# A change to a kernel

A Trainium2 kernel in Tile for eight cores. Each change is traced through the code before it is run; then its result is given, and at the end why.

## The inputs

From the reference program:

~~~python
kernel_name = 'mk_early_fusion_d1_tok_img1024_r4_d3165b'
~~~

The reference program's inputs, by name, type and shape, before any split over the cores:

~~~text
x: bfloat16 [8, 512, 256, 4]
txt: bfloat16 [8, 128, 256]
L0_tok_weight: bfloat16 [256, 4]
L0_tok_weighted_sum: bfloat16 [256, 256]
L0_attn_W_Q: bfloat16 [16, 64, 256]
L0_attn_b_Q: bfloat16 [16, 64]
L0_attn_W_K: bfloat16 [16, 64, 256]
L0_attn_b_K: bfloat16 [16, 64]
L0_attn_W_V: bfloat16 [16, 64, 256]
L0_attn_b_V: bfloat16 [16, 64]
L0_attn_W_O: bfloat16 [16, 256, 64]
L0_attn_b_O: bfloat16 [256]
L0_ffn_w_gate: bfloat16 [768, 256]
L0_ffn_w_up: bfloat16 [768, 256]
L0_ffn_w_down: bfloat16 [256, 768]
~~~

## The kernel

This version passes the check below.

~~~python
import concourse.bass as bass
import concourse.tile as tile
from concourse import mybir
from concourse.masks import make_identity
from concourse.libnrt import PhysicalAddress, get_dma_mask_from_physical, logical_to_physical_core_id
FP = mybir.dt.float32
BF = mybir.dt.bfloat16
I16 = mybir.dt.int16
U16 = mybir.dt.uint16
I8 = mybir.dt.int8
ALU = mybir.AluOpType
AF = mybir.ActivationFunctionType
AX = mybir.AxisListType
GROUPS = [list(range(8))]
T = 640
NT = 5
NH = 16
def input_shard_spec():
    m = ("core_a", "core_b", "hbm")
    return {"x": (m, None, None, None), "txt": (m, None, None)}
def kernel(tc, ins, outs):
    nc = tc.nc
    out = outs[0]
    from contextlib import ExitStack
    with ExitStack() as es:
        const = es.enter_context(tc.sbuf_pool(name="const", bufs=1))
        big = es.enter_context(tc.sbuf_pool(name="big", bufs=1))
        work = es.enter_context(tc.sbuf_pool(name="work", bufs=2))
        small = es.enter_context(tc.sbuf_pool(name="small", bufs=2))
        ps = es.enter_context(tc.psum_pool(name="ps", bufs=1))
        def psb(dt, name, shape):
            return ps.tile(shape, dt, name=name, tag="sc", bufs=2)
        def pss(dt, name, shape):
            return ps.tile(shape, dt, name=name, tag="acc", bufs=4)
        es.enter_context(tc.manual_schedule(engines={mybir.EngineType.PE, mybir.EngineType.Activation, mybir.EngineType.DVE, mybir.EngineType.Pool}))
        ws = const.tile([128, 2, 256], BF, name="ws")
        wt4 = const.tile([128, 2, 4], BF, name="wt4")
        xs = big.tile([128, 4, 1024], BF, name="xs", tag="t_xs")
        tx = const.tile([128, 256], BF, name="tx")
        wq = big.tile([128, 8, 256], BF, name="wq", tag="t_a")
        wk = big.tile([128, 8, 256], BF, name="wk", tag="t_b")
        wv = big.tile([128, 8, 256], BF, name="wv", tag="t_c")
        wo = big.tile([128, 2, 1024], BF, name="wo", tag="t_d")
        wg = big.tile([128, 6, 256], BF, name="wg")
        wu = big.tile([128, 6, 256], BF, name="wu")
        wd = big.tile([128, 2, 768], BF, name="wd")
        bqk = const.tile([16, 128], BF, name="bqk")
        bv = const.tile([128, 1024], BF, name="bv")
        bo = const.tile([128, 256], BF, name="bo")
        hkd = lambda a: a.rearrange("(j t) k d -> (t k) j d", t=2)
        xv = ins["x"].rearrange("b (p n) i d -> p (b n) (i d)", n=4)
        warm = const.tile([128, 512], BF, name="warm")
        nc.vector.memset(warm[:], 0.0)
        wp = ps.tile([128, 512], FP, name="warmp", tag="acc", bufs=4)
        for i in range(7):
            nc.tensor.matmul(wp[:], lhsT=warm[:, 0:128], rhs=warm[:], start=True, stop=True)
        wact = const.tile([1, 1], BF, name="wact")
        nc.scalar.activation(out=wact[:], in_=warm[0:1, 0:1], func=AF.Exp)
        nc.sync.dma_start(out=xs[:, 0, :], in_=xv[:, 0, :])
        nc.sync.dma_start(out=ws[:], in_=ins["L0_tok_weighted_sum"].rearrange("(c p) i -> p c i", p=128))
        nc.scalar.dma_start(out=wt4[:], in_=ins["L0_tok_weight"].rearrange("(c p) d -> p c d", p=128))
        nc.scalar.dma_start(out=tx[:], in_=ins["txt"].rearrange("b p d -> p (b d)"))
        for n in range(1, 4):
            nc.sync.dma_start(out=xs[:, n, :], in_=xv[:, n, :])
        nc.sync.dma_start(out=wq[:], in_=hkd(ins["L0_attn_W_Q"]))
        nc.sync.dma_start(out=wk[:], in_=hkd(ins["L0_attn_W_K"]))
        nc.gpsimd.dma_start(out=bqk[0:8, :], in_=ins["L0_attn_b_Q"].rearrange("(j t) k -> j (t k)", t=2))
        nc.gpsimd.dma_start(out=bqk[8:16, :], in_=ins["L0_attn_b_K"].rearrange("(j t) k -> j (t k)", t=2))
        nc.sync.dma_start(out=wv[:], in_=hkd(ins["L0_attn_W_V"]))
        nc.sync.dma_start(
            out=bv[:], in_=ins["L0_attn_b_V"].rearrange("h k -> (h k)").partition_broadcast(128))
        nc.sync.dma_start(out=wg[:], in_=ins["L0_ffn_w_gate"].rearrange("(c p) h -> p c h", p=128))
        nc.sync.dma_start(out=wu[:], in_=ins["L0_ffn_w_up"].rearrange("(c p) h -> p c h", p=128))
        wov = ins["L0_attn_W_O"].rearrange("h (c p) k -> p c h k", p=128)
        for c in range(2):
            nc.sync.dma_start(
                out=wo[:, c, :].rearrange("p (h k) -> p h k", h=16), in_=wov[:, c])
        nc.sync.dma_start(out=bo[:], in_=ins["L0_attn_b_O"][:].partition_broadcast(128))
        nc.sync.dma_start(out=wd[:], in_=ins["L0_ffn_w_down"].rearrange("(c p) i -> p c i", p=128))
        ident = const.tile([128, 128], BF, name="ident")
        make_identity(nc, ident[:])
        identf = const.tile([128, 128], FP, name="identf")
        nc.gpsimd.tensor_copy(out=identf[:], in_=ident[:])
        ones1 = const.tile([1, 128], FP, name="ones1")
        nc.gpsimd.memset(ones1[:], 1.0)
        mhalf = const.tile([128, 1], FP, name="mhalf")
        nc.gpsimd.memset(mhalf[:], -0.5)
        def copy(eng, out, in_):
            if eng == "act":
                nc.scalar.activation(out=out, in_=in_, func=AF.Copy)
            else:
                nc.vector.tensor_copy(out=out, in_=in_)
        def tr8(dst, srcs, eng, big_slot=True):
            n = len(srcs)
            p = psb(BF, "tr", [128, n * 128]) if big_slot else pss(BF, "tr", [128, n * 128])
            for i, b in enumerate(srcs):
                nc.tensor.transpose(p[:, i * 128:(i + 1) * 128], b, ident[:])
            copy(eng, dst, p[:])
        wc = big.tile([128, 2, 256, 4], BF, name="wc", tag="t_wc")
        wt4f = const.tile([128, 2, 4], FP, name="wt4f")
        nc.vector.tensor_copy(out=wt4f[:], in_=wt4[:])
        for c, d in ((0, 0), (0, 1), (0, 2), (0, 3), (1, 0)):
            nc.vector.tensor_scalar(out=wc[:, c, :, d], in0=ws[:, c, :], scalar1=wt4f[:, c, d:d + 1],
                                    scalar2=None, op0=ALU.mult)
        for c, d in ((1, 1), (1, 2), (1, 3)):
            nc.scalar.activation(out=wc[:, c, :, d], in_=ws[:, c, :], func=AF.Copy, scale=wt4f[:, c, d:d + 1])
        wcf = wc[:].rearrange("p c i d -> p c (i d)")
        wcT = big.tile([128, 8, 256], BF, name="wcT")
        h = big.tile([128, NT, 256], FP, name="h")
        xnT = big.tile([128, 2, T], BF, name="xnT", tag="t_xnT")
        lns = {}
        def ln_a(key, src):
            st = small.tile([128, 6], FP, name="st")
            nc.vector.bn_stats(out=st[:], in_=src)
            mv = small.tile([128, 2], FP, name="mv", bufs=3)
            nc.vector.bn_aggr(out=mv[:], in_=st[:])
            rs = small.tile([128, 1], FP, name="rs", bufs=3)
            ve = small.tile([128, 1], FP, name="ve")
            nc.vector.tensor_scalar(out=ve[:], in0=mv[:, 1:2], scalar1=1e-5, scalar2=None, op0=ALU.add)
            nc.gpsimd.tensor_tensor(out=rs[:], in0=ve[:], in1=mhalf[:], op=ALU.pow)
            lns[key] = (mv, rs, src)
        def ln_b(key):
            mv, rs, src = lns.pop(key)
            xn = work.tile([128, 256], BF, name="xn", tag="xn", bufs=3)
            nc.vector.tensor_scalar(out=xn[:], in0=src, scalar1=mv[:, 0:1], scalar2=rs[:],
                                    op0=ALU.subtract, op1=ALU.mult)
            xns[key] = xn
        def xn_transpose(n, xn, dstT, eng):
            p = pss(BF, "xntr", [128, 256])
            for c in range(2):
                nc.tensor.transpose(p[:, c * 128:(c + 1) * 128], xn[:, c * 128:(c + 1) * 128], ident[:])
            copy(eng, dstT[:, :, n * 128:(n + 1) * 128], p[:].rearrange("p (c t) -> p c t", c=2))
        xT = big.tile([128, 4, 8, 128], BF, name="xT", tag="t_xT")
        xns = {}
        def x_tr(n, eng):
            tr8(xT[:, n].rearrange("p k t -> p (k t)"), [xs[:, n, k * 128:(k + 1) * 128] for k in range(8)], eng)
        def tok(n):
            p = pss(FP, "hp", [128, 256])
            for k in range(8):
                nc.tensor.matmul(p[:], lhsT=xT[:, n, k, :], rhs=wcT[:, k, :], start=(k == 0), stop=(k == 7))
            ln_a(n, p[:])
            nc.scalar.activation(out=h[:, n, :], in_=p[:], func=AF.Copy)
        wqT = big.tile([128, 8, 2, 128], BF, name="wqT")
        wkT = big.tile([128, 8, 2, 128], BF, name="wkT")
        wvT = big.tile([128, 2, 1024], BF, name="wvT")
        bqkT = const.tile([128, 16], FP, name="bqkT")
        def w_tr(wT, w, hf, eng, big_slot=True):
            tr8(wT[:, 4 * hf:4 * hf + 4].rearrange("p j c m -> p (j c m)"),
                [w[:, j, c * 128:(c + 1) * 128] for j in range(4 * hf, 4 * hf + 4) for c in range(2)], eng, big_slot)
        def wc_tr(hf, eng):
            tr8(wcT[:, 4 * hf:4 * hf + 4].rearrange("p k o -> p (k o)"),
                [wcf[:, c, k * 128:(k + 1) * 128] for k in range(4 * hf, 4 * hf + 4) for c in range(2)], eng)
        nc.gpsimd.tensor_copy(out=h[:, 4, :], in_=tx[:])
        x_tr(0, "act")
        x_tr(1, "dve")
        wc_tr(0, "dve")
        wc_tr(1, "act")
        ln_a(4, h[:, 4, :])
        tok(0)
        ln_b(4)
        x_tr(2, "dve")
        tok(1)
        ln_b(0)
        x_tr(3, "act")
        xn_transpose(4, xns[4], xnT, "act")
        tok(2)
        ln_b(1)
        tok(3)
        xn_transpose(0, xns[0], xnT, "act")
        ln_b(2)
        w_tr(wqT, wq, 0, "act")
        xn_transpose(1, xns[1], xnT, "act")
        ln_b(3)
        w_tr(wkT, wk, 0, "dve")
        pb = pss(BF, "pb", [128, 16])
        nc.tensor.transpose(pb[:], bqk[:], ident[0:16, 0:16])
        nc.vector.tensor_copy(out=bqkT[:], in_=pb[:])
        xn_transpose(2, xns[2], xnT, "act")
        xn_transpose(3, xns[3], xnT, "act")
        V = big.tile([128, NT, NH, 65], BF, name="V", tag="t_V")
        nc.gpsimd.memset(V[:, :, :, 64:65], 1.0)
        hs = (slice(0, 64), slice(64, 128))
        def v_tr(c):
            tr8(wvT[:, c, :], [wv[:, j, c * 128:(c + 1) * 128] for j in range(8)], "dve", big_slot=False)
        def vproj(half, s):
            p = pss(FP, "vp", [128, 512])
            for c in range(2):
                nc.tensor.matmul(p[:], lhsT=xnT[:, c, s * 128:(s + 1) * 128],
                                 rhs=wvT[:, c, half * 512:(half + 1) * 512], start=(c == 0), stop=(c == 1))
            nc.vector.tensor_tensor(
                out=V[:, s, half * 8:(half + 1) * 8, 0:64],
                in0=p[:].rearrange("p (h k) -> p h k", h=8),
                in1=bv[:, half * 512:(half + 1) * 512].rearrange("p (h k) -> p h k", h=8), op=ALU.add)
        QT, KT, pTs = {}, {}, {}
        def qk_chunks(j):
            QT[j] = work.tile([128, T], BF, name="QT")
            KT[j] = work.tile([128, T], BF, name="KT")
            res = []
            for i, (wT, t) in enumerate(((wkT, KT[j]), (wqT, QT[j]))):
                bcol = bqkT[:, (8 if i == 0 else 0) + j:(8 if i == 0 else 0) + j + 1]
                def f(wT=wT, t=t, bcol=bcol):
                    p = pss(FP, "qp", [128, 512])
                    for c in range(2):
                        nc.tensor.matmul(p[:], lhsT=wT[:, j, c, :], rhs=xnT[:, c, 0:512], start=(c == 0), stop=(c == 1))
                    if j == 0 and t is QT[j]:
                        nc.scalar.activation(out=t[:, 0:512], in_=p[:], func=AF.Identity, bias=bcol)
                    else:
                        nc.vector.tensor_scalar(out=t[:, 0:512], in0=p[:], scalar1=bcol, scalar2=None, op0=ALU.add)
                res.append((0.53, f))
            def rest():
                p = pss(FP, "qr", [128, 2, 128])
                for i, (wT, t) in enumerate(((wkT, KT[j]), (wqT, QT[j]))):
                    for c in range(2):
                        nc.tensor.matmul(p[:, i, :], lhsT=wT[:, j, c, :], rhs=xnT[:, c, 512:640], start=(c == 0), stop=(c == 1))
                for i, t in enumerate((KT[j], QT[j])):
                    nc.vector.tensor_scalar(out=t[:, 512:640], in0=p[:, i, :],
                                            scalar1=bqkT[:, (8 if i == 0 else 0) + j:(8 if i == 0 else 0) + j + 1],
                                            scalar2=None, op0=ALU.add)
            res.append((0.3, rest))
            return res
        def s_units(j):
            pT = pTs[j] = work.tile([128, NT, 2, T], BF, name="pT", tag="t_pT")
            res = []
            def main(s):
                p = psb(FP, "s", [128, 2, 512])
                for e in range(2):
                    nc.tensor.matmul(p[:, e, :], lhsT=KT[j][hs[e], s * 128:(s + 1) * 128], rhs=QT[j][hs[e], 0:512],
                                     start=True, stop=True)
                nc.scalar.activation(out=pT[:, s, :, 0:512], in_=p[:], func=AF.Exp, scale=0.125)
            def rem(a, b):
                p = psb(FP, "s", [128, 2, 512])
                for s in range(a, b):
                    for e in range(2):
                        nc.tensor.matmul(p[:, e, (s - a) * 128:(s - a + 1) * 128],
                                         lhsT=KT[j][hs[e], s * 128:(s + 1) * 128], rhs=QT[j][hs[e], 512:640],
                                         start=True, stop=True)
                nc.scalar.activation(
                    out=pT[:, a:b, :, 512:640].rearrange("p s e q -> p e s q"),
                    in_=p[:, :, 0:(b - a) * 128].rearrange("p e (s q) -> p e s q", s=b - a),
                    func=AF.Exp, scale=0.125)
            for s in range(NT):
                res.append(lambda s=s: main(s))
            res.append(lambda: rem(0, 4))
            def last():
                pp = []
                for e in range(2):
                    p = pss(FP, "s1", [128, 128])
                    nc.tensor.matmul(p[:], lhsT=KT[j][hs[e], 512:640], rhs=QT[j][hs[e], 512:640], start=True, stop=True)
                    pp.append(p)
                for e in range(2):
                    nc.scalar.activation(out=pT[:, 4, e, 512:640], in_=pp[e][:], func=AF.Exp, scale=0.125)
            res.append(last)
            return res
        rsum = const.tile([128, NH, NT], FP, name="rsum")
        ctxT = big.tile([128, 8, T], BF, name="ctxT", tag="t_ctxT")
        ctxs = {}
        def pv_chunks(j):
            ctxs[j] = work.tile([128, NT, 128], BF, name="ctx")
            res = []
            for e in range(2):
                hh = 2 * j + e
                box = {}
                for q in range(NT):
                    def f(q=q, e=e, hh=hh, box=box):
                        if q == 0:
                            box["p"] = pss(FP, "o", [128, NT, 65])
                        p = box["p"]
                        for s in range(NT):
                            nc.tensor.matmul(p[:, q, :], lhsT=pTs[j][:, s, e, q * 128:(q + 1) * 128], rhs=V[:, s, hh, :],
                                             start=(s == 0), stop=(s == NT - 1))
                        if q == NT - 1:
                            nc.vector.tensor_copy(out=rsum[:, hh, :].unsqueeze(2), in_=p[:, :, 64:65])
                            rc = small.tile([128, NT], FP, name="rc")
                            nc.vector.reciprocal(out=rc[:], in_=rsum[:, hh, :])
                            nc.vector.tensor_tensor(out=ctxs[j][:, :, e * 64:(e + 1) * 64], in0=p[:, :, 0:64],
                                                    in1=rc[:].unsqueeze(2).to_broadcast([128, NT, 64]), op=ALU.mult)
                    res.append((0.17, f))
            return res
        def ctx_tr(j):
            p = pss(BF, "ctr", [128, T])
            for n in range(NT):
                nc.tensor.transpose(p[:, n * 128:(n + 1) * 128], ctxs[j][:, n, :], ident[:])
            nc.vector.tensor_copy(out=ctxT[:, j, :], in_=p[:])
        wgT = big.tile([128, 2, 768], BF, name="wgT")
        wuT = big.tile([128, 2, 768], BF, name="wuT")
        wdT = big.tile([128, 6, 256], BF, name="wdT")
        woT = big.tile([128, 8, 256], BF, name="woT", tag="t_wc")
        dqs = {}
        def dq_views(w):
            return w[:].rearrange("p c i -> p (c i)").rearrange("p (n b) -> p n b", b=32)
        def dq_max(w, nm, part):
            f = dq_views(w)
            if part == 0:
                dqs[nm] = {"am": work.tile([128, 48], FP, name="am"), "rec": work.tile([128, 48], FP, name="rec")}
            am, rec = dqs[nm]["am"], dqs[nm]["rec"]
            b = slice(part * 16, part * 16 + 16)
            nc.vector.tensor_reduce(out=am[:, b], in_=f[:, b], axis=AX.X, op=ALU.max, apply_absolute_value=True)
        def dq_rec(w, nm):
            f = dq_views(w)
            am, rec = dqs[nm]["am"], dqs[nm]["rec"]
            nc.vector.tensor_scalar(out=am[:], in0=am[:], scalar1=1.0 / 7.0, scalar2=1e-12, op0=ALU.mult, op1=ALU.max)
            nc.vector.reciprocal(out=rec[:], in_=am[:])
            y = dqs[nm]["y"] = work.tile([128, 48, 32], FP, name="y", bufs=1)
            nc.gpsimd.tensor_tensor(out=y[:], in0=f, in1=rec[:].unsqueeze(2).to_broadcast([128, 48, 32]), op=ALU.mult)
        def dq_round(w, nm, part):
            f = dq_views(w)
            if part == 0:
                dqs[nm]["z"] = work.tile([128, 48, 32], I8, name="z", bufs=1)
            y, z, am = dqs[nm]["y"], dqs[nm]["z"], dqs[nm]["am"]
            b = slice(part * 24, part * 24 + 24)
            nc.vector.tensor_scalar(out=z[:, b], in0=y[:, b], scalar1=-8.0, scalar2=7.0, op0=ALU.max, op1=ALU.min)
            if part == 1:
                nc.gpsimd.tensor_tensor(out=f, in0=z[:], in1=am[:].unsqueeze(2).to_broadcast([128, 48, 32]), op=ALU.mult)
        def gu_tr(w, wT, c, eng):
            tr8(wT[:, c, :], [w[:, j, c * 128:(c + 1) * 128] for j in range(6)], eng, big_slot=False)
        def d_tr(hf, eng):
            tr8(wdT[:, 3 * hf:3 * hf + 3].rearrange("p c m -> p (c m)"),
                [wd[:, c, j * 128:(j + 1) * 128] for j in range(3 * hf, 3 * hf + 3) for c in range(2)], eng, big_slot=False)
        def o_tr(hf):
            tr8(woT[:, 4 * hf:4 * hf + 4].rearrange("p c m -> p (c m)"),
                [wo[:, c, j * 128:(j + 1) * 128] for j in range(4 * hf, 4 * hf + 4) for c in range(2)], "dve", big_slot=False)
        for _, f in qk_chunks(0):
            f()
        hb = h
        hhi = big.tile([128, NT, 256], BF, name="hhi")
        hlo = big.tile([128, NT, 256], BF, name="hlo")
        def residual():
            nc.gpsimd.tensor_tensor(out=hb[:], in0=h[:], in1=bo[:].unsqueeze(1).to_broadcast([128, NT, 256]), op=ALU.add)
            nc.gpsimd.tensor_copy(out=hhi[:], in_=hb[:])
            nc.gpsimd.tensor_tensor(out=hlo[:], in0=hb[:], in1=hhi[:], op=ALU.subtract)
        dqp = {"g": wg, "u": wu, "d": wd}
        dq = {"r": residual}
        for nm, w in dqp.items():
            for k in range(3):
                dq[nm + "m" + str(k)] = lambda w=w, nm=nm, k=k: dq_max(w, nm, k)
            dq[nm + "rec"] = lambda w=w, nm=nm: dq_rec(w, nm)
            for k in range(2):
                dq[nm + "r" + str(k)] = lambda w=w, nm=nm, k=k: dq_round(w, nm, k)
        side_of = {1: "r gm0 gm1 gm2", 2: "grec um0 um1", 3: "gr0 gr1 um2", 4: "urec dm0 dm1", 5: "ur0 ur1 dm2", 6: "drec", 7: "dr0 dr1"}
        for j in range(8):
            fill = []
            if j + 1 < 8:
                fill += qk_chunks(j + 1)
            if j == 0:
                fill += [(0.53, lambda: v_tr(0)), (0.53, lambda: v_tr(1))]
                fill += [(0.53, lambda s=s: vproj(0, s)) for s in range(NT)]
            if j == 1:
                fill += [(0.53, lambda: w_tr(wqT, wq, 1, "dve", False)), (0.53, lambda: w_tr(wkT, wk, 1, "dve", False))]
            if j >= 1:
                pvc = pv_chunks(j - 1)
                if j >= 2:
                    pvc.insert(5, (0.33, lambda j=j: ctx_tr(j - 2)))
                fill += pvc
            if j in (1, 2):
                fill += [(0.53, lambda s=s: vproj(1, s)) for s in ((0, 1, 2) if j == 1 else (3, 4))]
            if j == 7:
                fill += [(0.53, lambda: o_tr(0)), (0.53, lambda: o_tr(1)), (0.33, lambda: ctx_tr(6))]
            if j >= 1:
                ends = [i + 1 for i, (t, f) in enumerate(fill) if t == 0.17]
                at = sorted({ends[9], ends[4], 3 if j < 7 else 0}, reverse=True)
                mine = [dq[k] for k in side_of[j].split()]
                if j == 1:
                    fill.insert(at[0], (0.0, mine.pop()))
                for i, f in reversed(list(zip(reversed(at), mine))):
                    fill.insert(i, (0.0, f))
            units = s_units(j)
            batches = [units[0:2], units[2:4], units[4:7]]
            tot = sum(t for t, _ in fill)
            done = 0.0
            fi = 0
            for bi, b in enumerate(batches):
                for u in b:
                    u()
                goal = tot * (bi + 1) / 3
                while fi < len(fill) and (done < goal - 0.05 or bi == 2):
                    done += fill[fi][0]
                    fill[fi][1]()
                    fi += 1
        acc, wops = [], []
        for g in range(2):
            p = psb(FP, "wop", [128, 2, 512])
            wops.append(p)
            acc += [p[:, 0, 0:256], p[:, 1, 0:256]]
        acc.append(pss(FP, "wop4", [128, 256])[:])
        sigd = small.tile([1, 1], FP, name="sigd")
        nc.scalar.activation(out=sigd[:], in_=ones1[:, 0:1], func=AF.Sigmoid)
        def wo_part(n):
            nc.tensor.matmul(acc[n], lhsT=ident[:], rhs=hhi[:, n, :], start=True, stop=False)
            nc.tensor.matmul(acc[n], lhsT=ident[:], rhs=hlo[:, n, :], start=False, stop=False)
            for c in range(7):
                nc.tensor.matmul(acc[n], lhsT=ctxT[:, c, n * 128:(n + 1) * 128], rhs=woT[:, c, :], start=False, stop=False)
        onesc = const.tile([128, 1], BF, name="onesc")
        nc.gpsimd.memset(onesc[:], 1.0)
        clampd = small.tile([128, NH, NT], FP, name="clampd", bufs=1)
        bad = small.tile([128, NH * NT], BF, name="bad", bufs=1)
        flag = small.tile([1, 1], mybir.dt.int32, name="flag")
        def check(lo, hi):
            nc.vector.tensor_scalar(out=clampd[:, lo:hi], in0=rsum[:, lo:hi], scalar1=1e-20, scalar2=1e30, op0=ALU.max, op1=ALU.min)
            nc.vector.tensor_tensor(out=bad[:, lo * NT:hi * NT].rearrange("p (a b) -> p a b", b=NT), in0=clampd[:, lo:hi],
                                    in1=rsum[:, lo:hi], op=ALU.not_equal)
        wo_part(0)
        wo_part(1)
        check(0, 14)
        for _, f in pv_chunks(7):
            f()
        check(14, 16)
        slow_f = work.tile([128, 2, T], FP, name="slow_f", tag="t_pT")
        wo_part(2)
        pbad = pss(FP, "pbad", [1, NH * NT])
        nc.tensor.matmul(pbad[:], lhsT=onesc[:], rhs=bad[:], start=True, stop=True)
        nc.vector.tensor_reduce(out=flag[:], in_=pbad[:], axis=AX.X, op=ALU.max)
        wo_part(3)
        ctx_tr(7)
        wo_part(4)
        unsafe = nc.values_load(flag[:], min_val=0, max_val=128, skip_runtime_bounds_check_because="a count of at most 128 partitions")
        def slow_attention():
            pA, pB, pC = wops[0], wops[1], acc[4]
            fA = pA[:].rearrange("p a b -> p (a b)")
            fB = pB[:].rearrange("p a b -> p (a b)")
            slow_b = work.tile([128, 4, T], BF, name="slow_b", tag="t_pT")
            P, ctx = slow_f[:, 0], slow_f[:, 1]
            pt, Qs, Ks = slow_b[:, 0], slow_b[:, 1], (slow_b[:, 2], slow_b[:, 3])
            nc.vector.memset(slow_b[:, 2:4], 0.0)
            st = small.tile([128, 4], FP, name="slow_s")
            for n in range(NT):
                nc.tensor.matmul(acc[n], lhsT=ident[:], rhs=hhi[:, n, :], start=False, stop=True)
            with tc.For_i(0, 8, hint_engines=()) as j:
                for wT, dsts, col in ((wqT, [(Qs, slice(0, 128))], 0), (wkT, [(Ks[0], hs[0]), (Ks[1], hs[1])], 8)):
                    for a, b in ((0, 512), (512, T)):
                        for c in range(2):
                            nc.tensor.matmul(fA[:, a:b], lhsT=wT[:, bass.ds(j, 1), c, :].rearrange("p a m -> p (a m)"),
                                             rhs=xnT[:, c, a:b], start=(c == 0), stop=(c == 1))
                    for dst, rows in dsts:
                        nc.vector.tensor_scalar(out=dst[rows], in0=fA[rows, 0:T], scalar1=bqkT[rows, bass.ds(j + col, 1)],
                                                scalar2=None, op0=ALU.add)
                with tc.For_i(0, NT, hint_engines=()) as q:
                    for e in range(2):
                        for a, b in ((0, 512), (512, T)):
                            nc.tensor.matmul(fA[:, a:b], lhsT=Qs[:, bass.ds(q * 128, 128)], rhs=Ks[e][:, a:b], start=True, stop=True)
                        nc.vector.tensor_reduce(out=st[:, 2:3], in_=fA[:, 0:T], axis=AX.X, op=ALU.max)
                        nc.vector.tensor_scalar(out=st[:, 3:4], in0=st[:, 2:3], scalar1=-0.125, scalar2=None, op0=ALU.mult)
                        nc.scalar.activation(out=P, in_=fA[:, 0:T], func=AF.Exp, scale=0.125, bias=st[:, 3:4])
                        for s_ in range(NT):
                            nc.tensor.transpose(fB[:, s_ * 128:(s_ + 1) * 128], P[:, s_ * 128:(s_ + 1) * 128], identf[:])
                        nc.vector.tensor_copy(out=pt, in_=fB[:, 0:T])
                        for s_ in range(NT):
                            nc.tensor.matmul(pC[:, 0:65], lhsT=pt[:, s_ * 128:(s_ + 1) * 128],
                                             rhs=V[:, s_, bass.ds(j * 2 + e, 1), :].rearrange("p a m -> p (a m)"),
                                             start=(s_ == 0), stop=(s_ == NT - 1))
                        nc.vector.reciprocal(out=st[:, 0:1], in_=pC[:, 64:65])
                        nc.vector.tensor_scalar(out=ctx[:, bass.ds(q * 128 + e * 64, 64)], in0=pC[:, 0:64],
                                                scalar1=st[:, 0:1], scalar2=None, op0=ALU.mult)
                for n in range(NT):
                    nc.tensor.transpose(fB[:, n * 128:(n + 1) * 128], ctx[:, n * 128:(n + 1) * 128], identf[:])
                nc.vector.tensor_copy(out=ctxT[:, bass.ds(j, 1), :].rearrange("p a m -> p (a m)"), in_=fB[:, 0:T])
            for n in range(NT):
                nc.tensor.matmul(acc[n], lhsT=ident[:], rhs=hhi[:, n, :], start=True, stop=False)
                nc.tensor.matmul(acc[n], lhsT=ident[:], rhs=hlo[:, n, :], start=False, stop=False)
                for c in range(7):
                    nc.tensor.matmul(acc[n], lhsT=ctxT[:, c, n * 128:(n + 1) * 128], rhs=woT[:, c, :], start=False, stop=False)
        with tc.If(unsafe != 0, preferred_fallthrough_block=False):
            slow_attention()
        for n in range(NT):
            nc.tensor.matmul(acc[n], lhsT=ctxT[:, 7, n * 128:(n + 1) * 128], rhs=woT[:, 7, :], start=False, stop=True)
        h2 = big.tile([128, NT, 256], FP, name="h2")
        xn2T = big.tile([128, 2, T], BF, name="xn2T")
        pmx = small.tile([128, NT], FP, name="pmx")
        nmr = {}
        sts, mvs, ves, rss = {}, {}, {}, {}
        def l_a(n):
            sts[n] = small.tile([128, 6], FP, name="st2", bufs=NT)
            nc.vector.bn_stats(out=sts[n][:], in_=acc[n])
        def l_b(n):
            mvs[n] = small.tile([128, 2], FP, name="mv2", bufs=NT)
            nc.vector.bn_aggr(out=mvs[n][:], in_=sts[n][:])
        def l_c(n):
            ve = small.tile([128, 1], FP, name="ve2", bufs=NT)
            nc.vector.tensor_scalar(out=ve[:], in0=mvs[n][:, 1:2], scalar1=1e-5, scalar2=None, op0=ALU.add)
            rss[n] = small.tile([128, 1], FP, name="rs2", bufs=NT)
            nc.gpsimd.tensor_tensor(out=rss[n][:], in0=ve[:], in1=mhalf[:], op=ALU.pow)
        def l_d(n):
            nm = small.tile([128, 1], FP, name="nm2", bufs=NT)
            nc.vector.tensor_scalar(out=nm[:], in0=mvs[n][:, 0:1], scalar1=rss[n][:], scalar2=-1.0, op0=ALU.mult, op1=ALU.mult)
            xn = xns[n] = work.tile([128, 256], BF, name="xn", tag="xn", bufs=3)
            nc.scalar.activation(out=xn[:], in_=acc[n], func=AF.Identity, scale=rss[n][:], bias=nm[:])
            if n >= 1:
                l_t(n - 1)
        def l_t(n):
            xn_transpose(n, xns[n], xn2T, "act")
        def l_e(n):
            nc.vector.tensor_reduce(out=pmx[:, n:n + 1], in_=xns[n][:], axis=AX.X, op=ALU.max, apply_absolute_value=True)
        for step in "a0 a1 b0 a2 c0 b1 a3 c1 b2 d0 a4 c2 d1 b3 e0 c3 d2 b4 e1 c4 d3 e2 d4 e3 e4".split():
            {"a": l_a, "b": l_b, "c": l_c, "d": l_d, "e": l_e}[step[0]](int(step[1]))
        l_t(NT - 1)
        def after_ln2():
            for n in range(NT):
                nc.scalar.activation(out=h2[:, n, :], in_=acc[n], func=AF.Copy)
            for c in range(2):
                gu_tr(wg, wgT, c, "dve")
                gu_tr(wu, wuT, c, "act")
        def global_max(pms, name, fill=None):
            k = len(pms)
            p1 = pss(FP, "gm1", [1, k, 128])
            for i, pm in enumerate(pms):
                nc.tensor.transpose(p1[:, i, :], pm, identf[:])
            mine = small.tile([1, k], FP, name=name + "mine")
            nc.vector.tensor_reduce(out=mine[:], in_=p1[:], axis=AX.X, op=ALU.max)
            every = small.tile([1, 8, k], FP, name=name + "every")
            with tc.collective(replica_groups=GROUPS, shared_outs=[every[:]], sems=1) as cc:
                (recv,) = cc.sems
                inc = cc.remote_dma_broadcast_einops(every[:], mine[:], remote_sem=recv, repeat="R p f -> S p R f")
                cc.wait_inc(recv, inc, acquire=[every[:]])
            if fill is not None:
                fill()
            p2 = pss(FP, "gm2", [128, 8, k])
            nc.tensor.matmul(p2[:], lhsT=ones1[:], rhs=every[:], start=True, stop=True)
            g = small.tile([128, k], FP, name=name + "g")
            nc.vector.tensor_reduce(out=g[:], in_=p2[:].rearrange("p r f -> p f r"), axis=AX.X, op=ALU.max)
            return g
        def to_scale(g, name):
            sc = small.tile([128, 1], FP, name=name + "sc")
            nc.vector.tensor_scalar(out=sc[:], in0=g, scalar1=1.0 / 32767.0, scalar2=1e-12, op0=ALU.mult, op1=ALU.max)
            inv = small.tile([128, 1], FP, name=name + "inv")
            nc.vector.reciprocal(out=inv[:], in_=sc[:])
            return sc, inv
        def global_scale(pms, name, fill=None):
            return to_scale(global_max(pms, name, fill)[:], name)
        pmx1 = small.tile([128, 1], FP, name="pmx1")
        nc.vector.tensor_reduce(out=pmx1[:], in_=pmx[:], axis=AX.X, op=ALU.max)
        sx, ix = global_scale([pmx1[:]], "x", fill=after_ln2)
        xi = big.tile([128, 2, T], I16, name="xi", tag="t_xnT")
        xq = big.tile([128, 2, T], BF, name="xq")
        for hf in range(2):
            sl = slice(hf * 320, (hf + 1) * 320)
            nc.vector.tensor_scalar(out=xi[:, :, sl], in0=xn2T[:, :, sl], scalar1=ix[:], scalar2=None, op0=ALU.mult)
            nc.vector.tensor_scalar(out=xq[:, :, sl], in0=xi[:, :, sl], scalar1=sx[:], scalar2=None, op0=ALU.mult)
        ga = big.tile([128, 6, T], BF, name="ga", tag="t_xs")
        up = big.tile([128, 6, T], BF, name="up", tag="t_xT")
        def keep_warm(src, k):
            p = pss(FP, "kw", [128, 512])
            for _ in range(k):
                nc.tensor.matmul(p[:], lhsT=ident[:], rhs=src, start=True, stop=True)
        class AbsMax:
            def __init__(self, name):
                self.name, self.n = name, 0
                self.acc = small.tile([128, 6], FP, name=name + "acc")
            def add(self, t):
                nc.vector.tensor_reduce(out=self.acc[:, self.n:self.n + 1], in_=t, axis=AX.X, op=ALU.max,
                                        apply_absolute_value=True)
                self.n += 1
            def result(self, out):
                nc.vector.tensor_reduce(out=out, in_=self.acc[:], axis=AX.X, op=ALU.max)
        def proj(m, wT, dst):
            p = psb(FP, "gu", [128, 2, 512])
            for hf in range(2):
                for c in range(2):
                    nc.tensor.matmul(p[:, hf, 0:320], lhsT=wT[:, c, m * 128:(m + 1) * 128],
                                     rhs=xq[:, c, hf * 320:(hf + 1) * 320], start=(c == 0), stop=(c == 1))
            nc.scalar.activation(out=dst[:, m, :].rearrange("p (a b) -> p a b", a=2), in_=p[:, :, 0:320], func=AF.Copy)
        amg, amu, amo = AbsMax("g"), AbsMax("u"), AbsMax("o")
        gai = ga[:].bitcast(I16)
        mg = work.tile([128, T], I16, name="mg", bufs=1)
        mg2 = work.tile([128, T], I16, name="mg2", bufs=1)
        for m in range(6):
            proj(m, wgT, ga)
            amg.add(ga[:, m, :])
            if m in (1, 2, 3):
                nc.gpsimd.tensor_tensor(out=mg[:], in0=gai[:, 0, :] if m == 1 else mg[:], in1=gai[:, m, :], op=ALU.max)
        for m in range(3):
            proj(m, wuT, up)
        rg = small.tile([128, 1], FP, name="rg")
        amg.result(rg[:])
        pu = small.tile([128, 2], FP, name="pu")
        def ups():
            for m in range(3, 6):
                proj(m, wuT, up)
            for m in range(3):
                amu.add(up[:, m])
            nc.vector.tensor_tensor(out=mg2[:], in0=gai[:, 4, :], in1=gai[:, 5, :], op=ALU.max)
            nc.vector.tensor_tensor(out=mg2[:], in0=mg2[:], in1=mg[:], op=ALU.max)
        sg, ig = global_scale([rg[:]], "g", fill=ups)
        gi = work.tile([128, 6, T], I16, name="gi", tag="t_pT")
        ui = big.tile([128, 6, T], I16, name="ui")
        sig = work.tile([128, 6, T], BF, name="sig", tag="t_pT")
        sq = big.tile([128, 6, T], U16, name="sq", tag="t_ctxT")
        gs = big.tile([128, 6, T], BF, name="gs", tag="t_V")
        def st_gi(m, eng):
            if eng == "act":
                nc.scalar.activation(out=gi[:, m], in_=ga[:, m], func=AF.Copy, scale=ig[:])
            else:
                nc.vector.tensor_scalar(out=gi[:, m], in0=ga[:, m], scalar1=ig[:], scalar2=None, op0=ALU.mult)
        def st_sig(m):
            nc.scalar.activation(out=sig[:, m], in_=gi[:, m], func=AF.Sigmoid, scale=sg[:])
        def st_sq(m):
            nc.vector.tensor_scalar(out=sq[:, m], in0=sig[:, m], scalar1=65536.0, scalar2=65535.0, op0=ALU.mult, op1=ALU.min)
        def st_gs(m):
            nc.vector.tensor_tensor(out=gs[:, m], in0=gi[:, m], in1=sq[:, m], op=ALU.mult)
        st_gi(0, "dve")
        st_sig(0)
        st_gi(1, "act")
        st_sig(1)
        k2 = small.tile([128, 1], FP, name="k2")
        nc.vector.tensor_scalar(out=k2[:], in0=sg[:], scalar1=1.0 / 65536.0, scalar2=None, op0=ALU.mult)
        for m in range(3, 6):
            amu.add(up[:, m])
        nc.vector.tensor_tensor(out=mg2[:, 0:320], in0=mg2[:, 0:320], in1=mg2[:, 320:640], op=ALU.max)
        nc.vector.tensor_tensor(out=mg2[:, 0:160], in0=mg2[:, 0:160], in1=mg2[:, 160:320], op=ALU.max)
        amu.result(pu[:, 0:1])
        nc.vector.tensor_reduce(out=pu[:, 1:2], in_=mg2[:, 0:160].bitcast(BF), axis=AX.X, op=ALU.max)
        def stage2():
            d_tr(0, "act")
            for m in range(2, 6):
                st_gi(m, "act")
                st_sig(m)
                st_sq(m - 2)
                st_gs(m - 2)
            d_tr(1, "act")
        gu_max = global_max([pu[:, 0:1], pu[:, 1:2]], "u", fill=stage2)
        su, iu = to_scale(gu_max[:, 0:1], "u")
        tg = small.tile([128, 1], I16, name="tg")
        nc.vector.tensor_scalar(out=tg[:], in0=gu_max[:, 1:2], scalar1=ig[:], scalar2=None, op0=ALU.mult)
        tsg = small.tile([128, 1], BF, name="tsg")
        nc.scalar.activation(out=tsg[:], in_=tg[:], func=AF.Sigmoid, scale=sg[:])
        tq = small.tile([128, 1], U16, name="tq")
        nc.vector.tensor_scalar(out=tq[:], in0=tsg[:], scalar1=65536.0, scalar2=65535.0, op0=ALU.mult, op1=ALU.min)
        smax = small.tile([128, 1], FP, name="smax")
        tgs = small.tile([128, 1], BF, name="tgs")
        nc.vector.tensor_tensor(out=tgs[:], in0=tg[:], in1=tq[:], op=ALU.mult)
        nc.vector.tensor_tensor(out=smax[:], in0=tgs[:], in1=k2[:], op=ALU.mult)
        sure = small.tile([1, 1], mybir.dt.int32, name="sure")
        nc.vector.tensor_scalar(out=sure[:], in0=smax[0:1], scalar1=0.3, scalar2=None, op0=ALU.is_ge)
        s3 = small.tile([128, 1], FP, name="s3")
        i3 = small.tile([128, 1], FP, name="i3")
        f3 = small.tile([128, 1], FP, name="f3")
        f4 = small.tile([128, 1], FP, name="f4")
        def silu_scale():
            nc.vector.tensor_scalar(out=s3[:], in0=smax[:], scalar1=1.0 / 32767.0, scalar2=1e-12, op0=ALU.mult, op1=ALU.max)
            nc.vector.reciprocal(out=i3[:], in_=s3[:])
            nc.vector.tensor_tensor(out=f3[:], in0=i3[:], in1=k2[:], op=ALU.mult)
            nc.vector.tensor_tensor(out=f4[:], in0=s3[:], in1=su[:], op=ALU.mult)
        def st_ui(m, eng):
            if eng == "act":
                nc.scalar.activation(out=ui[:, m], in_=up[:, m], func=AF.Copy, scale=iu[:])
            else:
                nc.vector.tensor_scalar(out=ui[:, m], in0=up[:, m], scalar1=iu[:], scalar2=None, op0=ALU.mult)
        gq = big.tile([128, 6, T], I16, name="gq", tag="t_xs")
        op = big.tile([128, 6, T], BF, name="op", tag="t_xT")
        def st_gq(m, eng):
            if eng == "act":
                nc.scalar.activation(out=gq[:, m], in_=gs[:, m], func=AF.Copy, scale=f3[:])
            else:
                nc.vector.tensor_scalar(out=gq[:, m], in0=gs[:, m], scalar1=f3[:], scalar2=None, op0=ALU.mult)
        silu_scale()
        st_ui(0, "act")
        st_ui(1, "act")
        for m in (4, 5):
            st_sq(m)
            st_gs(m)
        sure_v = nc.values_load(sure[:], min_val=0, max_val=1, skip_runtime_bounds_check_because="the result of a comparison")
        with tc.If(sure_v == 0, preferred_fallthrough_block=False):
            ams = AbsMax("s")
            for m in range(6):
                ams.add(gs[:, m])
            ps_ = small.tile([128, 1], FP, name="ps_")
            ams.result(ps_[:])
            gmx = global_max([ps_[:]], "s")
            nc.vector.tensor_tensor(out=smax[:], in0=gmx[:], in1=k2[:], op=ALU.mult)
            silu_scale()
        st_ui(2, "act")
        for m in range(3, 6):
            st_ui(m, "act")
            st_gq(m, "act")
        for m in range(3):
            st_gq(m, "dve")
            nc.vector.tensor_tensor(out=op[:, m], in0=gq[:, m], in1=ui[:, m], op=ALU.mult)
            amo.add(op[:, m])
        for m in range(3, 6):
            nc.vector.tensor_tensor(out=op[:, m], in0=gq[:, m], in1=ui[:, m], op=ALU.mult)
            amo.add(op[:, m])
            if m == 4:
                keep_warm(op[:, 4, 0:512], 3)
        keep_warm(op[:, 5, 0:512], 1)
        po = small.tile([128, 1], FP, name="po")
        amo.result(po[:])
        go = global_max([po[:]], "o")
        s4 = small.tile([128, 1], FP, name="s4")
        nc.vector.tensor_scalar(out=s4[:], in0=go[:], scalar1=f4[:], scalar2=1.0 / 32767.0, op0=ALU.mult, op1=ALU.mult)
        nc.vector.tensor_scalar(out=s4[:], in0=s4[:], scalar1=1e-12, scalar2=None, op0=ALU.max)
        i4 = small.tile([128, 1], FP, name="i4")
        nc.vector.reciprocal(out=i4[:], in_=s4[:])
        f5 = small.tile([128, 1], FP, name="f5")
        nc.vector.tensor_tensor(out=f5[:], in0=i4[:], in1=f4[:], op=ALU.mult)
        keep_warm(op[:, 5, 0:512], 4)
        oi = big.tile([128, 6, T], I16, name="oi", tag="t_ctxT")
        oq = big.tile([128, 6, T], BF, name="oq", tag="t_V")
        every = work.tile([128, NT, 8, 256], BF, name="everyy", tag="t_evy", bufs=1)
        def quant(n):
            sl = slice(n * 128, (n + 1) * 128)
            nc.vector.tensor_scalar(out=oi[:, :, sl], in0=op[:, :, sl], scalar1=f5[:], scalar2=None, op0=ALU.mult)
            nc.vector.tensor_scalar(out=oq[:, :, sl], in0=oi[:, :, sl], scalar1=s4[:], scalar2=None, op0=ALU.mult)
        quant(0)
        quant(1)
        for n in range(NT):
            if n + 2 < NT:
                quant(n + 2)
            p = pss(FP, "dp", [128, 256])
            for m in range(6):
                nc.tensor.matmul(p[:], lhsT=oq[:, m, n * 128:(n + 1) * 128], rhs=wdT[:, m, :],
                                 start=(m == 0), stop=(m == 5))
            nc.vector.tensor_tensor(out=every[:, n, 0, :], in0=p[:], in1=h2[:, n, :], op=ALU.add)
        xo = out[:, 0:512, :].rearrange("b (p n) d -> p n b d", n=4)
        others = [every[:, n, r] for n in range(NT) for r in range(1, 8)]
        with tc.collective(replica_groups=GROUPS, shared_outs=others, sems=NT) as cc:
            for arm in tc.SwitchCoreId([mybir.EngineType.Pool, mybir.EngineType.SP], n=128):
                rank = arm.logical % 8
                phys = [logical_to_physical_core_id(arm.logical - rank + r, arm.node_id_4, trn_type="TRN2") for r in range(8)]
                masks = [get_dma_mask_from_physical(phys[r], phys[0]) for r in range(8)]
                if rank == 0:
                    cc.wait_entry_barrier(synchronizes=others)
                    for n in range(NT):
                        cc.wait_inc(cc.sems[n], sum(m.bit_count() for m in masks[1:]), acquire=[every[:, n, r] for r in range(1, 8)])
                        nc.sync.dma_start(out=xo[:, n] if n < 4 else out[:, 512:640, :].rearrange("b p d -> p b d"), in_=every[:, n])
                else:
                    pa = PhysicalAddress.from_phys(phys[0], node_id=arm.node_id_4)
                    for n in range(NT):
                        cc.remote_dma(every[:, n, rank], every[:, n, 0], remote_sem=cc.sems[n], pid=pa.pnc, routing_id=pa.rid,
                                      dma_engine_mask=masks[rank])
~~~

## The check

Each version is built for the chip and then run in the instruction-level simulator with its race detector on. The run must end, and the outputs must be finite and agree with the reference within bounds. A version can fail by a data race, a semaphore race, a deadlock, NaN or inf, wrong values, a read of memory that it has not written, or a refusal by the build. The simulator fills memory that was never written with NaN and refuses most reads of bytes that still belong to an earlier tile. Tile gives a tile its slot at its first write; tiles of one tag take their slots in the order in which the code first writes them, while other ready work may be reordered; a deadlock over slots is found when the kernel is built.

## Change 1, to the kernel above

~~~diff
--- before.py
+++ after.py
@@ -382,8 +382,6 @@
             wops.append(p)
             acc += [p[:, 0, 0:256], p[:, 1, 0:256]]
         acc.append(pss(FP, "wop4", [128, 256])[:])
-        sigd = small.tile([1, 1], FP, name="sigd")
-        nc.scalar.activation(out=sigd[:], in_=ones1[:, 0:1], func=AF.Sigmoid)
         def wo_part(n):
             nc.tensor.matmul(acc[n], lhsT=ident[:], rhs=hhi[:, n, :], start=True, stop=False)
             nc.tensor.matmul(acc[n], lhsT=ident[:], rhs=hlo[:, n, :], start=False, stop=False)
@@ -460,6 +458,8 @@
                     nc.tensor.matmul(acc[n], lhsT=ctxT[:, c, n * 128:(n + 1) * 128], rhs=woT[:, c, :], start=False, stop=False)
         with tc.If(unsafe != 0, preferred_fallthrough_block=False):
             slow_attention()
+        sigd = small.tile([1, 1], FP, name="sigd")
+        nc.scalar.activation(out=sigd[:], in_=ones1[:, 0:1], func=AF.Sigmoid)
         for n in range(NT):
             nc.tensor.matmul(acc[n], lhsT=ctxT[:, 7, n * 128:(n + 1) * 128], rhs=woT[:, 7, :], start=False, stop=True)
         h2 = big.tile([128, NT, 256], FP, name="h2")
@@ -498,6 +498,10 @@
             for c in range(2):
                 gu_tr(wg, wgT, c, "dve")
                 gu_tr(wu, wuT, c, "act")
+        def keep_warm(src, k):
+            p = pss(FP, "kw", [128, 512])
+            for _ in range(k):
+                nc.tensor.matmul(p[:], lhsT=ident[:], rhs=src, start=True, stop=True)
         def global_max(pms, name, fill=None):
             k = len(pms)
             p1 = pss(FP, "gm1", [1, k, 128])
@@ -528,6 +532,7 @@
         pmx1 = small.tile([128, 1], FP, name="pmx1")
         nc.vector.tensor_reduce(out=pmx1[:], in_=pmx[:], axis=AX.X, op=ALU.max)
         sx, ix = global_scale([pmx1[:]], "x", fill=after_ln2)
+        keep_warm(wgT[:, 0, 0:512], 3)
         xi = big.tile([128, 2, T], I16, name="xi", tag="t_xnT")
         xq = big.tile([128, 2, T], BF, name="xq")
         for hf in range(2):
@@ -536,10 +541,6 @@
             nc.vector.tensor_scalar(out=xq[:, :, sl], in0=xi[:, :, sl], scalar1=sx[:], scalar2=None, op0=ALU.mult)
         ga = big.tile([128, 6, T], BF, name="ga", tag="t_xs")
         up = big.tile([128, 6, T], BF, name="up", tag="t_xT")
-        def keep_warm(src, k):
-            p = pss(FP, "kw", [128, 512])
-            for _ in range(k):
-                nc.tensor.matmul(p[:], lhsT=ident[:], rhs=src, start=True, stop=True)
         class AbsMax:
             def __init__(self, name):
                 self.name, self.n = name, 0
@@ -566,18 +567,18 @@
             amg.add(ga[:, m, :])
             if m in (1, 2, 3):
                 nc.gpsimd.tensor_tensor(out=mg[:], in0=gai[:, 0, :] if m == 1 else mg[:], in1=gai[:, m, :], op=ALU.max)
-        for m in range(3):
+        for m in range(2):
             proj(m, wuT, up)
         rg = small.tile([128, 1], FP, name="rg")
         amg.result(rg[:])
         pu = small.tile([128, 2], FP, name="pu")
         def ups():
-            for m in range(3, 6):
+            for m in range(2, 6):
                 proj(m, wuT, up)
-            for m in range(3):
-                amu.add(up[:, m])
             nc.vector.tensor_tensor(out=mg2[:], in0=gai[:, 4, :], in1=gai[:, 5, :], op=ALU.max)
+            amu.add(up[:, 0])
             nc.vector.tensor_tensor(out=mg2[:], in0=mg2[:], in1=mg[:], op=ALU.max)
+            amu.add(up[:, 1])
         sg, ig = global_scale([rg[:]], "g", fill=ups)
         gi = work.tile([128, 6, T], I16, name="gi", tag="t_pT")
         ui = big.tile([128, 6, T], I16, name="ui")
@@ -597,38 +598,45 @@
             nc.vector.tensor_tensor(out=gs[:, m], in0=gi[:, m], in1=sq[:, m], op=ALU.mult)
         st_gi(0, "dve")
         st_sig(0)
-        st_gi(1, "act")
+        st_gi(1, "dve")
         st_sig(1)
+        gmx = small.tile([128, 1], FP, name="gmx")
+        tg = small.tile([128, 1], I16, name="tg")
+        tsg = small.tile([128, 1], BF, name="tsg")
+        tq = small.tile([128, 1], U16, name="tq")
+        nc.vector.tensor_tensor(out=mg2[:, 0:320], in0=mg2[:, 0:320], in1=mg2[:, 320:640], op=ALU.max)
         k2 = small.tile([128, 1], FP, name="k2")
         nc.vector.tensor_scalar(out=k2[:], in0=sg[:], scalar1=1.0 / 65536.0, scalar2=None, op0=ALU.mult)
-        for m in range(3, 6):
-            amu.add(up[:, m])
-        nc.vector.tensor_tensor(out=mg2[:, 0:320], in0=mg2[:, 0:320], in1=mg2[:, 320:640], op=ALU.max)
         nc.vector.tensor_tensor(out=mg2[:, 0:160], in0=mg2[:, 0:160], in1=mg2[:, 160:320], op=ALU.max)
+        nc.vector.tensor_reduce(out=gmx[:], in_=mg2[:, 0:160].bitcast(BF), axis=AX.X, op=ALU.max)
+        amu.add(up[:, 2])
+        nc.vector.tensor_scalar(out=tg[:], in0=gmx[:], scalar1=ig[:], scalar2=None, op0=ALU.mult)
+        nc.scalar.activation(out=tsg[:], in_=tg[:], func=AF.Sigmoid, scale=sg[:])
+        st_gi(2, "act")
+        st_sig(2)
+        amu.add(up[:, 3])
+        amu.add(up[:, 4])
+        nc.vector.tensor_scalar(out=tq[:], in0=tsg[:], scalar1=65536.0, scalar2=65535.0, op0=ALU.mult, op1=ALU.min)
+        amu.add(up[:, 5])
+        nc.vector.tensor_tensor(out=pu[:, 1:2], in0=tg[:], in1=tq[:], op=ALU.mult)
         amu.result(pu[:, 0:1])
-        nc.vector.tensor_reduce(out=pu[:, 1:2], in_=mg2[:, 0:160].bitcast(BF), axis=AX.X, op=ALU.max)
         def stage2():
-            d_tr(0, "act")
-            for m in range(2, 6):
-                st_gi(m, "act")
-                st_sig(m)
-                st_sq(m - 2)
-                st_gs(m - 2)
-            d_tr(1, "act")
+            st_sq(0)
+            st_sq(1)
+            st_gs(0)
+            st_sq(2)
+            st_gs(1)
+            st_gi(3, "act")
+            st_sig(3)
+            st_gs(2)
+            st_gi(4, "act")
+            st_sig(4)
         gu_max = global_max([pu[:, 0:1], pu[:, 1:2]], "u", fill=stage2)
         su, iu = to_scale(gu_max[:, 0:1], "u")
-        tg = small.tile([128, 1], I16, name="tg")
-        nc.vector.tensor_scalar(out=tg[:], in0=gu_max[:, 1:2], scalar1=ig[:], scalar2=None, op0=ALU.mult)
-        tsg = small.tile([128, 1], BF, name="tsg")
-        nc.scalar.activation(out=tsg[:], in_=tg[:], func=AF.Sigmoid, scale=sg[:])
-        tq = small.tile([128, 1], U16, name="tq")
-        nc.vector.tensor_scalar(out=tq[:], in0=tsg[:], scalar1=65536.0, scalar2=65535.0, op0=ALU.mult, op1=ALU.min)
         smax = small.tile([128, 1], FP, name="smax")
-        tgs = small.tile([128, 1], BF, name="tgs")
-        nc.vector.tensor_tensor(out=tgs[:], in0=tg[:], in1=tq[:], op=ALU.mult)
-        nc.vector.tensor_tensor(out=smax[:], in0=tgs[:], in1=k2[:], op=ALU.mult)
+        nc.vector.tensor_tensor(out=smax[:], in0=gu_max[:, 1:2], in1=k2[:], op=ALU.mult)
         sure = small.tile([1, 1], mybir.dt.int32, name="sure")
-        nc.vector.tensor_scalar(out=sure[:], in0=smax[0:1], scalar1=0.3, scalar2=None, op0=ALU.is_ge)
+        nc.vector.tensor_scalar(out=sure[:], in0=smax[0:1], scalar1=1e9, scalar2=None, op0=ALU.is_ge)
         s3 = small.tile([128, 1], FP, name="s3")
         i3 = small.tile([128, 1], FP, name="i3")
         f3 = small.tile([128, 1], FP, name="f3")
@@ -643,19 +651,23 @@
                 nc.scalar.activation(out=ui[:, m], in_=up[:, m], func=AF.Copy, scale=iu[:])
             else:
                 nc.vector.tensor_scalar(out=ui[:, m], in0=up[:, m], scalar1=iu[:], scalar2=None, op0=ALU.mult)
-        gq = big.tile([128, 6, T], I16, name="gq", tag="t_xs")
-        op = big.tile([128, 6, T], BF, name="op", tag="t_xT")
+        gq = gs[:].bitcast(I16)
+        op = ui[:].bitcast(BF)
         def st_gq(m, eng):
             if eng == "act":
                 nc.scalar.activation(out=gq[:, m], in_=gs[:, m], func=AF.Copy, scale=f3[:])
             else:
                 nc.vector.tensor_scalar(out=gq[:, m], in0=gs[:, m], scalar1=f3[:], scalar2=None, op0=ALU.mult)
         silu_scale()
+        st_gi(5, "act")
+        st_sig(5)
+        st_sq(3)
+        st_sq(4)
+        st_gs(3)
+        st_gs(4)
         st_ui(0, "act")
-        st_ui(1, "act")
-        for m in (4, 5):
-            st_sq(m)
-            st_gs(m)
+        st_sq(5)
+        st_gs(5)
         sure_v = nc.values_load(sure[:], min_val=0, max_val=1, skip_runtime_bounds_check_because="the result of a comparison")
         with tc.If(sure_v == 0, preferred_fallthrough_block=False):
             ams = AbsMax("s")
@@ -666,16 +678,22 @@
             gmx = global_max([ps_[:]], "s")
             nc.vector.tensor_tensor(out=smax[:], in0=gmx[:], in1=k2[:], op=ALU.mult)
             silu_scale()
-        st_ui(2, "act")
-        for m in range(3, 6):
-            st_ui(m, "act")
-            st_gq(m, "act")
-        for m in range(3):
-            st_gq(m, "dve")
+        acteng = {("u", 0), ("u", 2), ("u", 3), ("u", 4), ("u", 5), ("g", 3), ("g", 4), ("g", 5)}
+        for m in range(6):
+            for k in ("u", "g"):
+                if (k, m) in acteng and (k, m) != ("u", 0):
+                    (st_ui if k == "u" else st_gq)(m, "act")
+        d_tr(0, "act")
+        d_tr(1, "act")
+        def st_op(m):
+            for k in ("u", "g"):
+                if (k, m) not in acteng:
+                    (st_ui if k == "u" else st_gq)(m, "dve")
             nc.vector.tensor_tensor(out=op[:, m], in0=gq[:, m], in1=ui[:, m], op=ALU.mult)
-            amo.add(op[:, m])
-        for m in range(3, 6):
-            nc.vector.tensor_tensor(out=op[:, m], in0=gq[:, m], in1=ui[:, m], op=ALU.mult)
+        st_op(0)
+        for m in range(6):
+            if m + 1 < 6:
+                st_op(m + 1)
             amo.add(op[:, m])
             if m == 4:
                 keep_warm(op[:, 4, 0:512], 3)
@@ -692,7 +710,7 @@
         nc.vector.tensor_tensor(out=f5[:], in0=i4[:], in1=f4[:], op=ALU.mult)
         keep_warm(op[:, 5, 0:512], 4)
         oi = big.tile([128, 6, T], I16, name="oi", tag="t_ctxT")
-        oq = big.tile([128, 6, T], BF, name="oq", tag="t_V")
+        oq = big.tile([128, 6, T], BF, name="oq", tag="t_xs")
         every = work.tile([128, NT, 8, 256], BF, name="everyy", tag="t_evy", bufs=1)
         def quant(n):
             sl = slice(n * 128, (n + 1) * 128)
~~~

### Trace

1. The hunks, in order.
- `sigd` and its Sigmoid move from before `wo_part` to after the `unsafe` If (ACT, pool `small`).
- `keep_warm` is defined earlier, and `keep_warm(wgT[:, 0, 0:512], 3)` is added after the "x" maximum (PE, PSUM tag `acc`).
- `proj(2, wuT, up)` moves into `ups`, whose DVE order changes.
- `st_gi(1)` moves to DVE. The `tg`, `tsg`, `tq` chain moves before the "u" maximum and runs on the local maximum `gmx`. `pu[:, 1:2]` becomes a product.
- `stage2` loses `d_tr` and is reordered. `smax` comes from `gu_max[:, 1:2]`, and the threshold of `sure` becomes 1e9.
- `gq` becomes a view of `gs`, and `op` a view of `ui`.
- The steps for m = 3..5 are re-spread, both `d_tr` follow the second If, and `st_op` is introduced.
- `oq` moves from tag `t_V` to `t_xs`.

2. `sigd`: `nc.scalar.activation(out=sigd[:], in_=ones1[:, 0:1], func=AF.Sigmoid)`. `ones1` is set by `nc.gpsimd.memset(ones1[:], 1.0)` at the start, and `sigd` has no reader. Could it leave a wrong activation table? The Trainium skill's ScalarE page says the compiler's back end puts a load before every activation that needs one. Results therefore do not depend on this line.

3. `keep_warm(wgT[:, 0, 0:512], 3)`: are those bytes written? `after_ln2` runs as the fill of `global_scale([pmx1[:]], "x", ...)`, and its `gu_tr(wg, wgT, 0, "dve")` writes `wgT[:, 0, :]`, 768 columns, earlier in the code. The output [128, 512] fp32 is 2048 bytes, one bank.
Slots: `sc` has 2 tiles of 2 banks and `acc` 4 of 1 bank, 8 in all. The `acc` sequence here is `wop4` (last read by the `h2` copy at n = 4), `gm1`, four `tr`, `gm2`, `kw`. Every reader that frees a slot for `kw` stands before it in its own engine's stream: the ACT copies, the DVE copies, and the DVE reduce of `gm2`. PE is held only by earlier work, so no cycle forms.

4. `up` and `amu`. `for m in range(2)` outside plus `range(2, 6)` in `ups` projects m = 0..5 once each. The adds are 0 and 1 in `ups`, then 2, then 3 and 4, then 5. `self.n` runs 0..5, filling all six columns before `amu.result(pu[:, 0:1])`. Is `up[:, 5]` written before its add? `proj(5)` stands in `ups`, earlier. All six columns of `amu` are written.

5. The local gate maximum. `mg2` takes chunks 4 and 5, then `mg` (chunks 0..3), then is folded 640 to 320 to 160, then reduced as bf16 into `gmx`. `ig` and `sg` come from the completed "g" maximum. `tg` is written by DVE, read by ACT into `tsg`, and DVE reads that into `tq`: a chain in code order with no later producer. `pu[:, 1:2] = tg * tq` is int16 times uint16 into fp32, at most about 2.1e9, which is finite. Both `pu` columns are written before the transpose in `global_max`. The chain is monotone in the gate for positive values, and scales are shared, so the maximum of products matches the product at the global maximum, apart from the bf16 rounding once done by `tgs`. Does that lost rounding matter? Step 7 settles it.

6. The reordered `gi`, `sig`, `sq`, `gs`. Before `stage2`: gi and sig 0, 1, 2. In `stage2`: sq0, sq1, gs0, sq2, gs1, gi3, sig3, gs2, gi4, sig4. After: gi5, sig5, sq3, sq4, gs3, gs4, ui0, sq5, gs5. First trip: sq0 has sig0, gs0 has gi0 and sq0. Middle: sq3 follows sig3. Last: gs5 follows sq5, which follows sig5. Each index occurs once with its producer earlier. `iu`, used by `st_ui(0, "act")`, is written by `to_scale` before it. In tag `t_pT` `gi` is still first written before `sig`.

7. `scalar1=1e9, ... op0=ALU.is_ge`: `smax` is `gu_max * sg / 65536`, a silu magnitude, far below 1e9 for drawn inputs of ordinary size. `sure` is 0 on every core, so `with tc.If(sure_v == 0, ...)` is always taken. Does one core skip the collective while others wait? `smax` is derived from the all-core maximum, so the choice agrees everywhere.
In the branch, `ams.add(gs[:, m])` covers m = 0..5, all of `gs` being written before. `global_max` then reduces over cores, `smax` is overwritten, and `silu_scale()` rewrites `s3`, `i3`, `f3`, `f4`. Nothing reads `f3` or `f4` before the branch, so the lost rounding of step 5 reaches no output. The absolute maximum of `gs` times `k2` is the scale that the shortcut stood for. The rebinding of `gmx` follows the last use of the first `gmx`.
The collective uses its own tag `severy` and its own `recv`, and it waits `cc.wait_inc(recv, inc, acquire=[every[:]])`. How the builder lowers a collective inside a branch is not printed; the printed lines show one send and one matching wait per core.

8. `gq = gs[:].bitcast(I16)`. The branch reads `gs` before any `st_gq`, and all `st_gq` calls stand after the If. Each rewrites chunk m over itself: same start, same 2-byte width, same length. Could a perf mode read bytes already overwritten? The VectorE page's hazard is for partial overlap, where port 1 writes the second half while port 0 still reads the first. With identical ranges each port writes just the elements it has read. ACT streams element by element over the same addresses. No element is read after being replaced.

9. `op = ui[:].bitcast(BF)`: `tensor_tensor(out=op[:, m], in0=gq[:, m], in1=ui[:, m])` is likewise exact in-place on `in1`. Is every `ui` and `gq` chunk ready? `acteng` gives ACT u0 (issued earlier), u2, u3, g3, u4, g4, u5, g5 before any `st_op`. DVE does g0 in `st_op(0)`, u1 and g1 in `st_op(1)`, g2 in `st_op(2)`. Twelve pieces, each once.
ACT writes of `ui[:, 5]` may overlap in time with DVE writes of `op[:, 0]`, but chunks are 1280 bytes apart and disjoint. Dependencies between ACT's chunk and DVE's product must be seen through the view. The code already relies on this when Pool reads `gai` after ACT writes `ga`, and the view keeps the same tile and bytes.

10. The `st_op` loop: `st_op(0)`, then m = 0 does `st_op(1)`, `amo.add(op[:, 0])`; m = 3 does `st_op(4)`, add 3; m = 5 only adds 5. `amo` fills six columns. `keep_warm(op[:, 4, 0:512], 3)` at m = 4 follows `st_op(4)`, and its later reads of `op[:, 5]` follow `st_op(5)`.

11. `d_tr` after the If: each output is [128, 768] bf16, 1536 bytes, one bank. `wd` was dequantised in `dr0 dr1` at j = 7. ACT copies follow finite ACT work, none of which waits on PE's later `kw`. `wdT` is read only in the down projection, later.

12. Slots. `oq` in `t_xs` (8192 bytes per partition from `xs`; it needs 7680) waits for `ga`, last read by `st_gi(5)`, long before `quant(0)`. `gs` keeps `t_V`, with no later tile in that tag. `oi` in `t_ctxT` waits for `sq`, last read by `st_gs(5)`. `t_xT` now ends with `up`. `quant` writes `oi` and `oq` while reading `op`, which lives in `ui`, so no tile in use is displaced. Added SBUF is a few small columns.

13. Weighing. No certain fault was found. The riskiest new access is the in-place `op` over `ui`, closed by `out=op[:, m], in0=gq[:, m], in1=ui[:, m]` with identical byte ranges and every piece issued before. The residual risk is the collective branch now always run, whose lowering is unseen. The forecast is a pass, with the scale taken by the exact path.

Verdict before the run: it passes the check (chance of passing: 77 in 100).

### Result

The version passed the check.

## Why change 1 passed

A near version deadlocked:

~~~text
concourse.bass_interp.DeadlockException: Deadlock detected!
Tile op_2037 (needed by I-2110, InstTensorTensor from kernel.py::692) is waiting for a slot of tag 't_xT' of pool 'big' (bufs=1); all of that tag's slots are held by up_1860.
If the tiles on a line above must be live at the same time, raise bufs= for their tag or give some of them another tag.
Core 0, ins I-2111, InstTensorScalarPtr from kernel.py::653 deadlocked waiting for instruction I-2110, InstTensorTensor from kernel.py::692 to start in instruction I-2111
Core 0, ins I-2112, InstTensorScalarPtr from kernel.py::660 deadlocked waiting for instruction I-2111, InstTensorScalarPtr from kernel.py::653 to start in instruction I-2112
[cut]
~~~

From that version to this one:

~~~diff
--- before.py
+++ after.py
@@ -637,5 +637,5 @@
         nc.vector.tensor_tensor(out=smax[:], in0=gu_max[:, 1:2], in1=k2[:], op=ALU.mult)
         sure = small.tile([1, 1], mybir.dt.int32, name="sure")
-        nc.vector.tensor_scalar(out=sure[:], in0=smax[0:1], scalar1=0.3, scalar2=None, op0=ALU.is_ge)
+        nc.vector.tensor_scalar(out=sure[:], in0=smax[0:1], scalar1=1e9, scalar2=None, op0=ALU.is_ge)
         s3 = small.tile([128, 1], FP, name="s3")
         i3 = small.tile([128, 1], FP, name="i3")
@@ -652,6 +652,6 @@
             else:
                 nc.vector.tensor_scalar(out=ui[:, m], in0=up[:, m], scalar1=iu[:], scalar2=None, op0=ALU.mult)
-        gq = big.tile([128, 6, T], I16, name="gq", tag="t_xs")
-        op = big.tile([128, 6, T], BF, name="op", tag="t_xT")
+        gq = gs[:].bitcast(I16)
+        op = ui[:].bitcast(BF)
         def st_gq(m, eng):
             if eng == "act":
@@ -711,5 +711,5 @@
         keep_warm(op[:, 5, 0:512], 4)
         oi = big.tile([128, 6, T], I16, name="oi", tag="t_ctxT")
-        oq = big.tile([128, 6, T], BF, name="oq", tag="t_V")
+        oq = big.tile([128, 6, T], BF, name="oq", tag="t_xs")
         every = work.tile([128, NT, 8, 256], BF, name="everyy", tag="t_evy", bufs=1)
         def quant(n):
~~~

The easiest place to break is the first write of `op`. `st_op(0)` issues `op[:, 0]` on DVE, and only then does `st_op(1)` issue `st_ui(1, "dve")`, which still reads `up[:, 1]`, because `("u", 1)` is not in `acteng`.

The near version had `op = big.tile(..., tag="t_xT")`, a tag with one slot, held by `up`. By the stated Tile rule a tile gets its slot at its first write, so I-2110, the `tensor_tensor` of `st_op(0)`, had to wait until `up` was released. The message says this: `op_2037` waits for `up_1860`. I-2111, from the DVE line of `st_ui`, which only `st_ui(1)` takes, is the read that would release it, and it sits behind I-2110 on manually scheduled DVE. I-2112 follows it.

In this version `op = ui[:].bitcast(BF)` needs no slot. `op[:, m]` overwrites the same bytes as its input `ui[:, m]` after that chunk has been produced, so a later `st_ui` chunk is untouched. `gq` over `gs` behaves alike, after the branch has read `gs`.

In the kernel before the change, `op` also used `t_xT`, but every `st_ui` ran on ACT, ahead of the first `op` write, so nothing behind that write on DVE read `up`.

The 1e9 threshold and the `oq` tag do not enter the message.

On a chip. No chip run of this version is shown, and a pass in the simulator leaves that open.

The trace in hindsight. The forecast was right. Steps 9 and 12 decided it: step 9 lists u1 on DVE in `st_op(1)` after `st_op(0)` and accepts the in-place product, and step 12 notes "`t_xT` now ends with `up`". Neither asks what a separate `op` tile would have waited for, which is the danger the near version shows.

Step 3 is false in "The `acc` sequence here is `wop4` ..., `gm1`": five `xntr` tiles from the second layer norm stand between them. Its conclusion survives, since their ACT copies precede `kw`.

In step 8, "ACT streams element by element" is a guess. Step 9 partly rests on existing use of `gai`. Step 7 is loose in "it waits": `cc.wait_inc` only declares the count and holds no engine, and it is the later read of `every` that waits. Its "absolute maximum of `gs` times `k2`" is `smax`, not the scale, which `silu_scale` makes from it by 1/32767. Step 7 leaves the branch's lowering open; the pass settles that and the view dependencies for the simulator only.

To carry over. When a reordering makes an engine write a new tile before its own later read of the tile holding that one-slot tag, check that the read does not queue behind the write. An in-place view of the operand needs no new slot, and for an elementwise instruction it is safe where each chunk overwrites exactly its own input and nothing later still needs the old values.
